# Completion tracking for the scatter of routed expert outputs, split over two semaphores by tile parity

A Trainium2 kernel in raw Bass, reviewed for correctness before it was run.

## The reference

~~~python
import numpy as np
import jax
import jax.numpy as jnp
def _softmax(x, axis=-1):
    return jax.nn.softmax(x, axis=axis)
def _gelu(x):
    return jax.nn.gelu(x, approximate=True)
def _silu(x):
    return jax.nn.silu(x)
def _sigmoid(x):
    return jax.nn.sigmoid(x)
def _layernorm(x, axis=-1, eps=1e-05):
    m = jnp.mean(x, axis=axis, keepdims=True)
    v = jnp.var(x, axis=axis, keepdims=True)
    return (x - m) / jnp.sqrt(v + eps)
def _scatter_add(tgt, idx, src, axis=0):
    return tgt.at[idx].add(src)
def _segment_sum(src, seg, n):
    return jax.ops.segment_sum(src, seg, n)
kernel_name = 'mk_prb_d1_jaxref_r8_d2275f'
def setup_inputs(seed: int=0):
    np.random.seed(seed)
    _w = jnp.asarray
    def _L0_attn_setup():
        import jax, jax.numpy as jnp
        import numpy as np
        B, S, E, H = (2, 256, 128, 8)
        DH = E // H
        F = DH // 2
        key = jax.random.key(seed)
        ks = jax.random.split(key, 7)
        sc = E ** (-0.5)
        return {'x': jax.random.normal(ks[0], (B, S, E), dtype=jnp.float32), 'Wq': jax.random.normal(ks[1], (E, E), dtype=jnp.float32) * sc, 'Wk': jax.random.normal(ks[2], (E, E), dtype=jnp.float32) * sc, 'Wv': jax.random.normal(ks[3], (E, E), dtype=jnp.float32) * sc, 'norm_w': jnp.ones((H, DH), dtype=jnp.float32), 'Wo': jax.random.normal(ks[4], (E, E), dtype=jnp.float32) * sc, 'bo': jnp.zeros((E,), dtype=jnp.float32), 'diff_weight': jnp.float32(0.2)}
    _L0_attn_in = _L0_attn_setup()
    def _L0_ffn_setup():
        import jax, jax.numpy as jnp
        import numpy as np
        D_MODEL, FF_DIM = (128, 256)
        N_SHARED, N_ROUTED, TOP_K = (1, 8, 2)
        BATCH, SEQ = (2, 256)
        key = jax.random.key(seed)
        ks = jax.random.split(key, 8)
        init = lambda k, shape: jax.random.normal(k, shape, jnp.float32) * 0.02
        x = jax.random.normal(ks[0], (BATCH, SEQ, D_MODEL), jnp.float32)
        Wg = init(ks[1], (D_MODEL, N_ROUTED))
        Ws1 = init(ks[2], (D_MODEL, FF_DIM))
        Ws3 = init(ks[3], (D_MODEL, FF_DIM))
        Ws2 = init(ks[4], (FF_DIM, D_MODEL))
        We1 = init(ks[5], (N_ROUTED, D_MODEL, FF_DIM))
        We3 = init(ks[6], (N_ROUTED, D_MODEL, FF_DIM))
        We2 = init(ks[7], (N_ROUTED, FF_DIM, D_MODEL))
        return {'x': x, 'Wg': Wg, 'Ws1': Ws1, 'Ws3': Ws3, 'Ws2': Ws2, 'We1': We1, 'We3': We3, 'We2': We2}
    _L0_ffn_in = _L0_ffn_setup()
    _d = {'L0_attn_x': _L0_attn_in['x'], 'L0_attn_Wq': _L0_attn_in['Wq'], 'L0_attn_Wk': _L0_attn_in['Wk'], 'L0_attn_Wv': _L0_attn_in['Wv'], 'L0_attn_norm_w': _L0_attn_in['norm_w'], 'L0_attn_Wo': _L0_attn_in['Wo'], 'L0_attn_bo': _L0_attn_in['bo'], 'L0_attn_diff_weight': _L0_attn_in['diff_weight'], 'L0_ffn_Wg': _L0_ffn_in['Wg'], 'L0_ffn_Ws1': _L0_ffn_in['Ws1'], 'L0_ffn_Ws3': _L0_ffn_in['Ws3'], 'L0_ffn_Ws2': _L0_ffn_in['Ws2'], 'L0_ffn_We1': _L0_ffn_in['We1'], 'L0_ffn_We3': _L0_ffn_in['We3'], 'L0_ffn_We2': _L0_ffn_in['We2']}
    _x0 = _d['L0_attn_x']
    _d['L0_attn_x'] = jax.random.normal(jax.random.fold_in(jax.random.key(seed), 1), (8, 512, 128), dtype=_x0.dtype)
    del _x0
    return _d
def reference(L0_attn_x, L0_attn_Wq, L0_attn_Wk, L0_attn_Wv, L0_attn_norm_w, L0_attn_Wo, L0_attn_bo, L0_attn_diff_weight, L0_ffn_Wg, L0_ffn_Ws1, L0_ffn_Ws3, L0_ffn_Ws2, L0_ffn_We1, L0_ffn_We3, L0_ffn_We2):
    def _L0_attn_ref(x, Wq, Wk, Wv, norm_w, Wo, bo, diff_weight):
        import jax, jax.numpy as jnp
        import numpy as np
        B, S, E, H = (2, 256, 128, 8)
        DH = E // H
        F = DH // 2
        b, s, e = x.shape
        qs = (x @ Wq.T).reshape(b, s, H, 2, F)
        ks_ = (x @ Wk.T).reshape(b, s, H, 2, F)
        vs = (x @ Wv.T).reshape(b, s, H, DH)
        scale = F ** (-0.5)
        scores = jnp.einsum('bqhif,bkhif->ibhqk', qs, ks_) * scale
        atts = jax.nn.softmax(scores, axis=-1)
        att = atts[0] - diff_weight * atts[1]
        o = jnp.einsum('bhqk,bkhe->bqhe', att, vs)
        eps = jnp.finfo(o.dtype).eps
        rms = jax.lax.rsqrt(jnp.mean(o * o, axis=(-2, -1), keepdims=True) + eps)
        normed = (o * rms * norm_w).reshape(b, s, e)
        return (normed @ Wo.T + bo) * (1.0 - diff_weight)
    def _L0_ffn_ref(x, Wg, Ws1, Ws3, Ws2, We1, We3, We2):
        import jax, jax.numpy as jnp
        import numpy as np
        D_MODEL, FF_DIM = (128, 256)
        N_SHARED, N_ROUTED, TOP_K = (1, 8, 2)
        BATCH, SEQ = (2, 256)
        B, S, d = x.shape
        E = Wg.shape[1]
        xf = x.reshape(-1, d)
        T = xf.shape[0]
        gates = jax.nn.sigmoid(xf @ Wg)
        vals, idx = jax.lax.top_k(gates, TOP_K)
        vals = vals / vals.sum(axis=-1, keepdims=True)
        w = jnp.zeros((T, E), x.dtype).at[jnp.arange(T)[:, None], idx].add(vals)
        shared = jax.nn.silu(xf @ Ws1) * (xf @ Ws3) @ Ws2
        h = jax.nn.silu(jnp.einsum('td,edf->tef', xf, We1)) * jnp.einsum('td,edf->tef', xf, We3)
        routed = jnp.einsum('tef,efd,te->td', h, We2, w)
        out = (shared + routed) / (N_SHARED + TOP_K)
        return out.reshape(B, S, d)
    x = L0_attn_x
    xn = _layernorm(x, axis=-1)
    x = x + _L0_attn_ref(xn, L0_attn_Wq, L0_attn_Wk, L0_attn_Wv, L0_attn_norm_w, L0_attn_Wo, L0_attn_bo, L0_attn_diff_weight) + _L0_ffn_ref(xn, L0_ffn_Wg, L0_ffn_Ws1, L0_ffn_Ws3, L0_ffn_Ws2, L0_ffn_We1, L0_ffn_We3, L0_ffn_We2)
    return x
_drawn_inputs = setup_inputs
def setup_inputs(seed=0):
    import zlib
    import numpy as np
    out = dict(_drawn_inputs(seed))
    spreads = {'L0_attn_norm_w': (1.0, 0.2), 'L0_attn_bo': (0.0, 0.1)}
    factors = {'L0_ffn_Wg': 8.0,
     'L0_ffn_Ws1': 8.0,
     'L0_ffn_Ws3': 8.0,
     'L0_ffn_Ws2': 8.0,
     'L0_ffn_We1': 8.0,
     'L0_ffn_We3': 8.0,
     'L0_ffn_We2': 8.0}
    for name, (base, spread) in spreads.items():
        noise = np.random.default_rng([zlib.crc32(name.encode()), seed]).standard_normal(out[name].shape)
        drawn = base * np.exp(spread * noise) if base else spread * noise
        out[name] = jnp.asarray(drawn.astype(out[name].dtype))
    for name, factor in factors.items():
        out[name] = (out[name] * factor).astype(out[name].dtype)
    return out
~~~

## The kernel before

This version failed with a semaphore race:

~~~text
SemaphoreRace: SP (I-310) waits for semaphore $186 y_scattered >= 32, which can be met by Pool (I-1474) (incremented it to 16), Pool (I-1477) (incremented it to 32) and also by Pool (I-1482) (incremented it to 48), Pool (I-1485) (incremented it to 64): on hardware the wait may pass after either.
~~~

Parts that the change does not touch are left out, as marked.

~~~python
import concourse.bass as bass
from concourse import mybir
from contextlib import ExitStack
def differential_attention_moe_block(
    nc: bass.Bass,
    x_in: bass.AP,
    wqkv: bass.AP,
    wo: bass.AP,
    norm_w: bass.AP,
    bo: bass.AP,
    diff_weight: bass.AP,
    wgate: bass.AP,
    wexp: bass.AP,
    out: bass.AP,
):
    f32 = mybir.dt.float32
    f32r = mybir.dt.float32r
    bf16 = mybir.dt.bfloat16
    i32 = mybir.dt.int32
    ALU = mybir.AluOpType
    ACT = mybir.ActivationFunctionType
    AX = mybir.AxisListType.X
    BATCH, SEQ, D = x_in.shape
    P = 128
    H, DH, MAPS = 8, 16, 2
    FD = DH // MAPS
    HM = H * MAPS
    E = wgate.shape[1]
    FF = 256
    FC = FF // P
    TOPK, SHARED = 2, 1
    QT = SEQ // P
    NT = BATCH * QT
    PARTS, BAND, STEP = 2, 64, 8
    TERMS = BAND - PARTS
    COLS = HM // 2
    HC = COLS // 2
    GROUPS = HM // 4
    QUADS = GROUPS * QT
    SLOTS = BATCH * QUADS
    SCALE = float(FD) ** -0.5
    LN_EPS, RMS_EPS = 1e-5, 2.0 ** -23
    VW, NP = 32, 8
    TOK = 256
    SH_TILES = BATCH * SEQ // TOK
    RT_TILES = BATCH * SEQ * TOPK // TOK + E - 1
    TILES = SH_TILES + RT_TILES
    ROWS = RT_TILES * TOK
    CMAX = BATCH * SEQ // TOK
    NW = 3
    POST = 6
    LEAD = 11
    SH_AT = [10 + 2 * i for i in range(SH_TILES)]
    RT_AT = [43 + 71 * r // (RT_TILES - 1) for r in range(RT_TILES)]
    TILE_AT = SH_AT + RT_AT
    LOAD_Y0 = RT_AT[-1] + 4
    COMBINE_AT = [LOAD_Y0 + 2 + b for b in range(BATCH - 1)]
    LN_AT = [None, None, 0, 1, 3, 4, 6, 7]
    PREFIX_AT = 14
# ... lines 60 to 62 left out
    W = D + 1
    NX = 4
    q_places, k_places = ((0, 4), (1, 5)), ((0, 1), (4, 5))
    TOKENS = BATCH * SEQ
    xs = nc.dram_tensor("xs", (ROWS, W), f32, kind="Internal").ap()
    yt = nc.dram_tensor("yt", (TOPK * TOKENS + P, D), f32, kind="Internal").ap()
# ... lines 69 to 77 left out
    with ctx:
        def sb(name, shape, dt=f32):
            return ctx.enter_context(nc.sbuf_tensor(name, shape, dt))
        def pb(name):
            return ctx.enter_context(nc.psum_tensor(name, [P, SEQ], f32))
        def sem(name):
            return ctx.enter_context(nc.semaphore(name))
# ... lines 85 to 100 left out
        wrt = [wrt_all[:, i * 3 * FF:(i + 1) * 3 * FF] for i in range(NW)]
        base = sb("base", [P, NT, D])
        xn = sb("xn", [P, NT, W])
        xT = sb("xT", [P, BATCH, SEQ])
        stats = sb("stats", [P, NT, 6])
        mv = sb("mv", [P, NT, 2])
        ve = sb("ve", [P, NT])
        rstd = sb("rstd", [P, NT])
        nbias = sb("nbias", [P, NT])
        qparts = sb("qparts", [P, PARTS, SEQ], f32r)
        kparts = sb("kparts", [P, PARTS, SEQ], f32r)
        qop = [sb(f"qop{i}", [P, COLS, SEQ], f32r) for i in range(2)]
        kop = [sb(f"kop{i}", [P, COLS, SEQ], f32r) for i in range(2)]
        vop = [sb(f"vop{i}", [P, QT, H, VW]) for i in range(2)]
        rowmax = [sb(f"rowmax{i}", [P, 2, HC, QT]) for i in range(2)]
        mparts = [sb(f"mparts{i}", [P, QT, PARTS, 2, HC], f32r) for i in range(2)]
        mres = [sb(f"mres{i}", [P, QT, 2, HC]) for i in range(2)]
        mrows = [sb(f"mrows{i}", [PARTS * 2 * HC, SEQ]) for i in range(2)]
        probs = sb("probs", [P, NP, SEQ])
        oT = [sb(f"oT{i}", [P, SEQ]) for i in range(2)]
        o_all = [sb(f"o_all{i}", [P, QT, 4, DH + 1]) for i in range(2)]
        o_inv = [sb(f"o_inv{i}", [P, QT, 4]) for i in range(2)]
        o_sc = [sb(f"o_sc{i}", [P, QT, 4, DH]) for i in range(2)]
        o_n = [sb(f"o_n{i}", [P, QT, D]) for i in range(2)]
        sq = sb("sq", [P, D])
        o_ss = sb("o_ss", [P, 3, QT])
        nT = sb("nT", [P, SEQ])
        xst = [sb(f"xst{i}", [P, 2, W]) for i in range(NX)]
        xsT = [sb(f"xsT{i}", [P, TOK]) for i in range(2)]
        tb = [sb(f"tb{i}", [P, FC, TOK]) for i in range(2)]
        ub = [sb(f"ub{i}", [P, FC, TOK]) for i in range(2)]
        hid = [sb(f"hid{i}", [P, FC, TOK]) for i in range(2)]
        ysb = [sb(f"ysb{i}", [P, 2, D]) for i in range(2)]
        def scratch(at, blocks):
            return wrt_all[:, at * NT * E:(at + blocks) * NT * E].rearrange("p (i e) -> p i e", e=E)
        eg, gate, hot1, hot2 = [scratch(i, 1) for i in range(4)]
        scan = [scratch(6, 2), scratch(4, 2)]
        pre = scratch(8, 1)
        cand = sb("cand", [P, NT, E])
        hot = sb("hot", [P, NT, E])
        rank = sb("rank", [P, E])
        tops = sb("tops", [P, 8, NT])
        wts = sb("wts", [P, TOPK, NT])
        step256 = sb("step256", [P, CMAX])
        cnt = sb("cnt", [P, E, CMAX])
        ecnt = [sb(f"ecnt{i}", [P, 2 * E]) for i in range(2)]
        ebase = sb("ebase", [P, E])
        jrow = sb("jrow", [1, RT_TILES])
        jge = sb("jge", [1, RT_TILES, E])
        jexp = sb("jexp", [1, RT_TILES])
        jidx = sb("jidx", [1, RT_TILES], i32)
        slot_i = sb("slot_i", [P, TOPK, NT], i32)
        gbuf = [(xn[:, :, 0:D] if b < BATCH // 2 else xT[:, :, :].rearrange("p b (t d) -> p (b t) d", d=D))
                [:, b % 4 * 8:b % 4 * 8 + 8, :].rearrange("p (k t) d -> p k t d", k=TOPK) for b in range(BATCH)]
        S = [pb(f"S{i}") for i in range(2)]
        ST = [pb(f"ST{i}") for i in range(2)]
        O = pb("O")
        F = [pb(f"F{i}") for i in range(3)]
        def st_bank(n):
            return ST[n % 2] if n < RING4 or n % 4 < 2 else S[n % 2]
        def s_bank(n):
            return S[n % 2] if n >= 4 * LEAD or n % 4 < 2 else ST[n % 2]
        s_x = [sem(f"x_loaded{b}") for b in range(BATCH)]
        s_wqkv, s_small, s_wsh = sem("wqkv_loaded"), sem("small_loaded"), sem("wsh_loaded")
        s_id, s_idb, s_const, s_half, s_wo = sem("ident_set"), sem("ident_b_set"), sem("const_steps"), sem("half_set"), sem("wo_scaled")
        s_pads, s_kone, s_ones, s_v0, s_tri = sem("op_zeroed"), sem("k_ones_set"), sem("ones_set"), sem("v_set"), sem("tri_set")
        s_pz, s_fill, s_rset = sem("zero_rows_set"), sem("xs_filled"), sem("route_consts")
        s_ln, s_rstd, s_nb, s_xn, s_bias = sem("ln_steps"), sem("rstd_ready"), sem("nbias_ready"), sem("xn_ready"), sem("bias_added")
        s_xT, s_xTc, s_z, s_eg = sem("xT_ready"), sem("xT_copied"), sem("z_ready"), sem("gate_exp")
        s_rt, s_pre, s_pc, s_sc = sem("route_steps"), sem("prefix_ready"), sem("prefix_copied"), sem("xs_scattered")
        s_q, s_k, s_v = sem("q_ready"), sem("k_ready"), sem("v_ready")
        s_q1, s_k1, s_qr, s_kr, s_vc = sem("q_hi"), sem("k_hi"), sem("q_lo"), sem("k_lo"), sem("v_copied")
        s_lay = [sem("op_half0"), sem("op_half1")]
        s_s, s_mx, s_ms, s_mT, s_mc = sem("s_ready"), sem("max_done"), sem("max_parts"), sem("mT_ready"), sem("m_copied")
        s_ml = [sem("m_rows0"), sem("m_rows1")]
        s_st, s_p, s_av, s_oe = sem("st_ready"), sem("probs_ready"), sem("av_done"), sem("O_copied")
        s_ot, s_oc, s_inv, s_un = sem("oT_ready"), sem("o_all_ready"), sem("o_inv_ready"), sem("unpack_steps")
        s_ss, s_rms, s_nT, s_nc, s_pj, s_pd = sem("ss_steps"), sem("rms_ready"), sem("nT_ready"), sem("nT_copied"), sem("proj_ready"), sem("proj_added")
        s_wl = [sem(f"w_loaded{i}") for i in range(NW)]
        s_xl = [sem(f"xs_loaded{i}") for i in range(NX)]
        s_xt, s_xtc = sem("xsT_ready"), sem("xsT_copied")
        s_h1, s_h3, s_th, s_u, s_hid = sem("h1_ready"), sem("h3_ready"), sem("tanh_ready"), sem("u_ready"), sem("hid_ready")
        s_y, s_ysh, s_yc = sem("y_ready"), sem("shared_added"), sem("y_copied")
        s_ids, s_ys = sem("row_ids_set"), sem("y_scattered")
        s_g = [sem(f"gathered{b}") for b in range(BATCH)]
        s_cmb, s_out = sem("combine_steps"), sem("out_stored")
        block = ctx.enter_context(nc.Block())
        LN_A = 9
        R_HOT, R_IDX, R_STEPS = 14, 38, 41
        R_DVE = {n: 40 + n if n < 14 else 54 + n - 14 for n in range(19)} | {
            24: 62, 25: 63, 34: 68, 35: 69, 36: 70, 37: 71, 38: 72, 39: 73, 40: 74}
        R_POOL = {n: 14 if n < 24 else 15 for n in (19, 20, 21, 22, 23, 26, 27, 28, 29, 30, 31, 32, 33)}
        def lay_part(engine, par, hf, src, parts, op, a, places):
            for r in places[a]:
                engine.dma_start(op[par][r::STEP, HC * hf:HC * hf + HC, :].bitcast(f32),
                                 parts[src, a, :].bitcast(f32)).then_inc(s_lay[hf], 16)
        @block.sync
        def _(sp):
            def load_x(b):
                sp.dma_start(base[:, QT * b:QT * b + QT, :], x_in[b].rearrange("(t p) d -> p t d", p=P)).then_inc(s_x[b], 16)
            def lay_q(b, hf):
                src = slice(64 * hf, 64 * hf + 64)
                sp.wait_ge(s_q1, b + 1)
                lay_part(sp, b % 2, hf, src, qparts, qop, 0, q_places)
                sp.wait_ge(s_qr, b + 1)
                lay_part(sp, b % 2, hf, src, qparts, qop, 1, q_places)
            def lay_k(b, hf):
                src = slice(64 * hf, 64 * hf + 64)
                sp.wait_ge(s_k1, b + 1)
                lay_part(sp, b % 2, hf, src, kparts, kop, 0, k_places)
                sp.wait_ge(s_kr, b + 1)
                lay_part(sp, b % 2, hf, src, kparts, kop, 1, k_places)
            def lay_half(b, hf):
                lay_q(b, hf)
                lay_k(b, hf)
            def lay_m(n):
                par, hf = n // 2 % 2, n % 2
                sp.wait_ge(s_mc, n + 1)
                for a in range(PARTS):
                    for h in range(2):
                        at, src = h * BAND + TERMS + a, (a * 2 + h) * HC
                        sp.dma_start(qop[par][at:at + 1, HC * hf:HC * hf + HC, :].bitcast(f32),
                                     mrows[n % 2][src:src + HC, :]).then_inc(s_ml[hf], 16)
            def load_tile(r):
                if r == 0:
                    sp.wait_ge(s_rt, R_STEPS)
                e = sp.value_load(jidx[0:1, r:r + 1], min_val=0, max_val=E - 1)
                if r >= NW:
                    sp.wait_ge(s_y, SH_TILES + r - NW + 1)
                sp.dma_start(wrt[r % NW][:, :], wexp[bass.ds(e, 1), :, :].rearrange("e p f -> (e p) f")).then_inc(s_wl[r % NW], 16)
                if r == 0:
                    sp.wait_ge(s_sc, 16 * TOPK * NT)
                if r >= NX:
                    sp.wait_ge(s_ys, 16 * 2 * (r - NX + 1))
                sp.dma_start(xst[r % NX][:, :, :], xs[TOK * r:TOK * r + TOK, :].rearrange("(p s) d -> p s d", s=2)).then_inc(s_xl[r % NX], 16)
            def load_y(b):
                if b == 0:
                    sp.wait_ge(s_ys, 16 * 2 * RT_TILES)
                    sp.wait_ge(s_xT, BATCH)
                if b == BATCH // 2:
                    sp.wait_ge(s_v, BATCH)
                    sp.wait_ge(s_h3, TILES)
                for k in range(TOPK):
                    at = TOKENS * k + SEQ * b
                    sp.dma_start(gbuf[b][:, k, :, :], yt[at:at + SEQ, :].rearrange("(t p) d -> p t d", p=P)).then_inc(s_g[b], 16)
            def store_out(n):
                if n < BATCH - 1:
                    sp.wait_ge(s_cmb, 8 * (n + 1))
                else:
                    sp.wait_ge(s_pd, QT * BATCH)
                sp.dma_start(out[n].rearrange("(t p) d -> p t d", p=P), base[:, QT * n:QT * n + QT, :]).then_inc(s_out, 16)
            load_x(0)
            sp.dma_start(wqkvT[:, :, :], wqkv).then_inc(s_wqkv, 16)
            load_x(1)
            sp.dma_start(wg[:, :], wgate).then_inc(s_small, 16)
            sp.dma_start(dw_col[:, :], diff_weight.partition_broadcast(P)).then_inc(s_small, 16)
            sp.dma_start(bo_row[:, :], bo.partition_broadcast(P)).then_inc(s_small, 16)
            sp.dma_start(nw_col[:, :], norm_w.rearrange("h (e o) -> (h e) o", o=1)).then_inc(s_small, 16)
            sp.dma_start(woT[:, :], wo).then_inc(s_small, 16)
            sp.dma_start(wsh[:, :], wexp[E]).then_inc(s_wsh, 16)
            load_x(2)
            sp.wait_ge(s_pads, 2)
            lay_q(0, 0)
            lay_half(0, 1)
            for b in range(3, BATCH):
                load_x(b)
            sp.wait_ge(s_ones, 1)
            sp.wait_ge(s_pads, 4)
            for i in range(2):
                for h in range(2):
                    at = h * BAND + TERMS
                    sp.dma_start(kop[i][at:at + PARTS, :, :].bitcast(f32),
                                 oT[0][0:PARTS, :].unsqueeze(1).to_broadcast([PARTS, COLS, SEQ])).then_inc(s_kone, 16)
            sp.wait_ge(s_pz, 1)
            sp.wait_ge(s_ids, 1)
            for slot in range(-LEAD, SLOTS + POST):
                b, s = slot // QUADS, slot % QUADS
                if s == 0 and 1 <= b + 1 < BATCH:
                    if b >= 1:
                        sp.wait_ge(s_st, 4 * QUADS * b)
                    lay_half(b + 1, 1)
                if s == 9 and 1 <= b + 2 < BATCH:
                    if b >= 0:
                        sp.wait_ge(s_st, 4 * (QUADS * b + 8))
                    lay_half(b + 2, 0)
                if s == 7 and 0 <= b < BATCH:
                    lay_m(2 * b + 1)
                if s == 15 and 0 <= b + 1 < BATCH:
                    lay_m(2 * (b + 1))
                if FILL0 <= slot < FILL0 + FILLS:
                    sp.dma_start(xs.rearrange("(p n r) d -> n p r d", p=P, n=FILLS)[slot - FILL0],
                                 xst[0][:, 0:1, :].to_broadcast([P, FILL_ROWS, W])).then_inc(s_fill, 16)
                r = routed(tile_at(slot + 3))
                if r is not None:
                    load_tile(r)
                if LOAD_Y0 <= slot < LOAD_Y0 + BATCH:
                    load_y(slot - LOAD_Y0)
                if slot - 1 in COMBINE_AT:
                    store_out(COMBINE_AT.index(slot - 1))
            store_out(BATCH - 1)
            sp.wait_ge(s_out, 16 * BATCH)
        def over(col, width):
            return col.unsqueeze(2).to_broadcast([col.shape[0], col.shape[1], width])
        @block.gpsimd
        def _(gp):
            G = nc.gpsimd
            G.memset(half[:, :], -0.5).then_inc(s_half, 1)
            G.memset(ident[:, :], 0.0).then_inc(s_id, 1)
            G.memset(ident_b[:, :], 0.0).then_inc(s_idb, 1)
            gp.wait_ge(s_id, 1)
            G.affine_select(out=ident[:, :], in_=ident[:, :], compare_op=ALU.not_equal, fill=1.0, base=0,
                            pattern=[[-1, P]], channel_multiplier=1).then_inc(s_id, 1)
            gp.wait_ge(s_idb, 1)
            G.affine_select(out=ident_b[:, :], in_=ident_b[:, :], compare_op=ALU.not_equal, fill=1.0, base=0,
                            pattern=[[-1, P]], channel_multiplier=1).then_inc(s_idb, 1)
            gp.wait_ge(s_half, 1)
            def ln_pow(b):
                gp.wait_ge(s_ln, LN_A * (b + 1))
                G.tensor_tensor(rstd[:, QT * b:QT * b + QT], ve[:, QT * b:QT * b + QT], half[:, :], ALU.pow).then_inc(s_rstd, 1)
            def normalise(b):
                gp.wait_ge(s_nb, b + 1)
                for i in range(QT * b, QT * b + QT):
                    G.tensor_scalar(xn[:, i, 0:D], base[:, i, :], rstd[:, i:i + 1], nbias[:, i:i + 1], ALU.mult, ALU.add).then_inc(s_xn, 1)
            def add_bias(b):
                if b == 0:
                    gp.wait_ge(s_const, 4)
                gp.wait_ge(s_xn, QT * (b + 1))
                rows = base[:, QT * b:QT * b + QT, :]
                G.tensor_tensor(rows, rows, bo_row[:, :].unsqueeze(1).to_broadcast([P, QT, D]), ALU.add).then_inc(s_bias, 1)
            def unpack(b, g):
                n = GROUPS * b + g
                gp.wait_ge(s_inv, n + 1)
                if n >= 2:
                    gp.wait_ge(s_un, 3 * (n - 1))
                odd = o_inv[n % 2][:, :, :].rearrange("p t (h i) -> p t h i", i=MAPS)[:, :, :, 1]
                G.tensor_scalar(odd, odd, ndw[:, 0:1], None, ALU.mult).then_inc(s_un, 1)
                gp.wait_ge(s_un, 3 * n + 1)
                G.tensor_tensor(o_sc[n % 2][:, :, :, :], o_all[n % 2][:, :, :, 0:DH],
                                o_inv[n % 2][:, :, :].unsqueeze(3).to_broadcast([P, QT, 4, DH]), ALU.mult).then_inc(s_un, 1)
                gp.wait_ge(s_un, 3 * n + 2)
                if g == 0 and b >= 2:
                    gp.wait_ge(s_nT, b - 1)
                    gp.wait_ge(s_ss, (QT + 1) * (b - 1))
                both = o_sc[n % 2][:, :, :, :].rearrange("p t (h i) e -> p t h i e", i=MAPS)
                G.tensor_tensor(o_n[b % 2][:, :, 2 * DH * g:2 * DH * (g + 1)].rearrange("p t (h e) -> p t h e", h=2),
                                both[:, :, :, 0, :], both[:, :, :, 1, :], ALU.add).then_inc(s_un, 1)
            def rms_pow(b):
                gp.wait_ge(s_ss, (QT + 1) * (b + 1))
                G.tensor_tensor(o_ss[:, 2, :], o_ss[:, 1, :], half[:, :], ALU.pow).then_inc(s_rms, 1)
            def row_ids(k):
                if k:
                    gp.wait_ge(s_sc, 16 * NT * k)
                G.iota(xn[:, :, D:W].bitcast(i32), pattern=[[P, NT], [0, 1]], base=TOKENS * k, channel_multiplier=1).then_inc(s_ids, 1)
            def scatter(n):
                k, i = n // NT, n % NT
                if n == 0:
                    gp.wait_ge(s_fill, 16 * FILLS)
                    gp.wait_ge(s_rt, R_IDX)
                    gp.wait_ge(s_xn, NT)
                if i == 0:
                    row_ids(k)
                    gp.wait_ge(s_ids, k + 2)
                G.indirect_dma_start(xs[:, :], bass.IndirectOffsetOnAxis(ap=slot_i[:, k, i:i + 1], axis=0),
                                     xn[:, i, :], None).then_inc(s_sc, 16)
            def scatter_y(r):
                gp.wait_ge(s_yc, r + 1)
                gp.wait_ge(s_xl[r % NX], 16 * (r // NX + 1))
                for i in range(2):
                    G.indirect_dma_start(yt[:, :], bass.IndirectOffsetOnAxis(ap=xst[r % NX][:, i, D:W].bitcast(i32), axis=0),
                                         ysb[r % 2][:, i, :], None).then_inc(s_ys, 16)
            def route(n):
                gp.wait_ge(s_rt, n)
                if n == 19:
                    gp.wait_ge(s_pc, 1)
                if 19 <= n < 24:
                    a, c, d = scan[(n - 19) % 2], scan[(n - 18) % 2], 1 << (n - 19)
                    G.tensor_tensor(c[:, NT:2 * NT, :], a[:, NT:2 * NT, :], a[:, NT - d:2 * NT - d, :], ALU.add).then_inc(s_rt, 1)
                if 26 <= n < 29:
                    a, c, d = ecnt[(n - 26) % 2], ecnt[(n - 25) % 2], 1 << (n - 26)
                    G.tensor_tensor(c[:, E:2 * E], a[:, E:2 * E], a[:, E - d:2 * E - d], ALU.add).then_inc(s_rt, 1)
                if n == 29:
                    G.tensor_scalar(ebase[:, :], ecnt[1][:, E - 1:2 * E - 1], float(TOK), None, ALU.mult).then_inc(s_rt, 1)
                if n == 30:
                    G.tensor_tensor(cand[:, :, :], scan[1][:, NT - 1:2 * NT - 1, :],
                                    ebase[:, :].unsqueeze(1).to_broadcast([P, NT, E]), ALU.add).then_inc(s_rt, 1)
                if n == 31:
                    G.tensor_tensor(cand[:, :, :], pre[:, :, :], cand[:, :, :], ALU.add).then_inc(s_rt, 1)
                if n == 32:
                    G.tensor_tensor(hot1[:, :, :], hot1[:, :, :], cand[:, :, :], ALU.mult).then_inc(s_rt, 1)
                if n == 33:
                    G.tensor_tensor(hot2[:, :, :], hot2[:, :, :], cand[:, :, :], ALU.mult).then_inc(s_rt, 1)
            G.memset(qop[0][:, :, :].bitcast(f32), 0.0).then_inc(s_pads, 1)
            ln_pow(0)
            G.memset(tri[:, :], 0.0).then_inc(s_tri, 1)
            G.memset(ones_w[:, :], 1.0).then_inc(s_tri, 1)
            ln_pow(1)
            gp.wait_ge(s_tri, 2)
            G.affine_select(out=tri[:, :], in_=tri[:, :], compare_op=ALU.is_ge, fill=1.0, base=0,
                            pattern=[[-1, P]], channel_multiplier=1).then_inc(s_tri, 1)
            for i in range(2):
                G.memset(vop[i][:, :, :, :], 0.0).then_inc(s_v0, 1)
            gp.wait_ge(s_v0, 2)
            for i in range(2):
                G.memset(vop[i][:, :, :, DH:DH + 1], 1.0).then_inc(s_v0, 1)
            G.memset(qop[1][:, :, :].bitcast(f32), 0.0).then_inc(s_pads, 1)
            G.memset(kop[1][:, :, :].bitcast(f32), 0.0).then_inc(s_pads, 1)
            G.memset(xst[0][:, 0, 0:D], 0.0).then_inc(s_pz, 1)
            G.iota(xst[0][:, 0, D:W].bitcast(i32), pattern=[[0, 1]], base=TOPK * TOKENS, channel_multiplier=1).then_inc(s_ids, 1)
            add_bias(0)
            add_bias(1)
            G.iota(step256[:, :], pattern=[[TOK, CMAX]], base=0, channel_multiplier=0,
                   allow_small_or_imprecise_dtypes=True).then_inc(s_rset, 1)
            G.iota(jrow[:, :], pattern=[[1, RT_TILES]], base=0, channel_multiplier=0,
                   allow_small_or_imprecise_dtypes=True).then_inc(s_rset, 1)
            for i in range(2):
                G.memset(scan[i][:, 0:NT, :], 0.0).then_inc(s_rset, 1)
                G.memset(ecnt[i][:, 0:E], 0.0).then_inc(s_rset, 1)
            gp.wait_ge(s_rset, 6)
            scat = 0
            for slot in range(-LEAD, SLOTS + POST):
                b, s = slot // QUADS, slot % QUADS
                x = norm_at(slot)
                if x is not None:
                    ln_pow(x)
                    normalise(x)
                    add_bias(x)
                if s == 2 and 1 <= b:
                    unpack(b - 1, 3)
                if s == 3 and 1 <= b:
                    rms_pow(b - 1)
                if s in (6, 10, 14) and 0 <= b < BATCH:
                    unpack(b, (s - 6) // 4)
                for n in range(R_STEPS):
                    if R_POOL.get(n) == slot:
                        route(n)
                if slot >= SCAT0:
                    for _ in range(3):
                        if scat < TOPK * NT:
                            scatter(scat)
                            scat += 1
                r = routed(tile_at(slot - 3))
                if r is not None:
                    scatter_y(r)
        @block.scalar
        def _(act):
            A = nc.scalar.activation
            def normalise(b):
                act.wait_ge(s_nb, b + 1)
                for i in range(QT * b, QT * b + QT):
                    A(xn[:, i, 0:D], base[:, i, :], ACT.Identity, bias=nbias[:, i:i + 1], scale=rstd[:, i:i + 1]).then_inc(s_xn, 1)
            def copy_xT(b):
                act.wait_ge(s_xT, b + 1)
                A(xT[:, b, :], (ST[1] if b == 1 else F[0])[:, :], ACT.Copy).then_inc(s_xTc, 1)
            def copy_q(b):
                act.wait_ge(s_q, b + 1)
                if b >= 1:
                    act.wait_ge(s_lay[0], 16 * 8 * b)
                    act.wait_ge(s_lay[1], 16 * 8 * b)
                A(qparts[:, 0, :], F[1 if b == 0 else 2][:, :], ACT.Copy).then_inc(s_q1, 1)
            def copy_k(b):
                act.wait_ge(s_k, b + 1)
                if b >= 1:
                    act.wait_ge(s_lay[0], 16 * 8 * b)
                    act.wait_ge(s_lay[1], 16 * 8 * b)
                A(kparts[:, 0, :], F[2][:, :], ACT.Copy).then_inc(s_k1, 1)
            def copy_v(b):
                act.wait_ge(s_v, b + 1)
                if b == 0:
                    act.wait_ge(s_v0, 4)
                A(vop[b % 2][:, :, :, 0:DH], F[2][:, :].rearrange("p (t h e) -> p t h e", t=QT, h=H), ACT.Copy).then_inc(s_vc, 1)
            def copy_m(n):
                act.wait_ge(s_mT, n + 1)
                if n >= 2:
                    act.wait_ge(s_ml[n % 2], 64 * (n // 2))
                A(mrows[n % 2][:, :], F[2][0:PARTS * 2 * HC, :], ACT.Copy).then_inc(s_mc, 1)
            def copy_O(b, g):
                n = GROUPS * b + g
                act.wait_ge(s_av, QT * (n + 1))
                if n >= 2:
                    act.wait_ge(s_ot, n - 1)
                if n == 0:
                    act.wait_ge(s_kone, 64)
                A(oT[n % 2][:, :], O[:, :], ACT.Copy).then_inc(s_oe, 1)
            def copy_o(b, g):
                n = GROUPS * b + g
                act.wait_ge(s_ot, n + 1)
                if n >= 2:
                    act.wait_ge(s_un, 3 * (n - 2) + 2)
                A(o_all[n % 2][:, :, :, :], F[2][:, :].rearrange("p (t j c) -> p t j c", t=QT, j=4)[:, :, :, 0:DH + 1],
                  ACT.Copy).then_inc(s_oc, 1)
            def copy_nT(b):
                act.wait_ge(s_nT, b + 1)
                if b >= 1:
                    act.wait_ge(s_pj, b)
                A(nT[:, :], F[2][:, :], ACT.Copy).then_inc(s_nc, 1)
            def copy_xsT(r):
                act.wait_ge(s_xt, r + 1)
                if r >= 2:
                    act.wait_ge(s_h3, SH_TILES + r - 1)
                A(xsT[r % 2][:, :], F[0][:, 0:TOK], ACT.Copy).then_inc(s_xtc, 1)
            def tanh_half(j):
                act.wait_ge(s_h1, j + 1)
                if j >= 2:
                    act.wait_ge(s_u, j - 1)
                A(tb[j % 2][:, :, :].rearrange("p c t -> p (c t)"), F[0][:, :], ACT.Tanh, scale=0.5).then_inc(s_th, 1)
            def copy_y(r):
                act.wait_ge(s_y, SH_TILES + r + 1)
                if r >= 2:
                    act.wait_ge(s_ys, 16 * 2 * (r - 1))
                A(ysb[r % 2][:, :, :].rearrange("p s d -> p (s d)"), F[2][:, 0:TOK], ACT.Copy).then_inc(s_yc, 1)
            def exp_tile(slot, k):
                n = 4 * slot + k
                act.wait_ge(s_st, n + 1)
                if n >= NP:
                    act.wait_ge(s_av, slot - 1)
                A(probs[:, n % NP, :], st_bank(n)[:, :], ACT.Exp, scale=SCALE).then_inc(s_p, 1)
            def gate_exp(b0, b1, bank):
                act.wait_ge(s_z, b1)
                A(eg[:, QT * b0:QT * b1, :].rearrange("p i e -> p (i e)"), bank[:, 0:(b1 - b0) * QT * E], ACT.Exp, scale=-1.0).then_inc(s_eg, 1)
            def copy_prefix():
                act.wait_ge(s_pre, 1)
                act.wait_ge(s_rset, 6)
                A(wrt_all[:, 7 * NT * E:9 * NT * E], F[0][:, :], ACT.Copy).then_inc(s_pc, 1)
            normalise(0)
            copy_xT(0)
            normalise(1)
            copy_q(0)
            copy_k(0)
            act.wait_ge(s_pads, 2)
            act.wait_ge(s_k1, 1)
            lay_part(act, 0, 0, slice(0, 64), kparts, kop, 0, k_places)
            copy_xT(1)
            act.wait_ge(s_kr, 1)
            lay_part(act, 0, 0, slice(0, 64), kparts, kop, 1, k_places)
            gate_exp(0, 2, O)
            for slot in range(-LEAD, SLOTS + POST):
                b, s = slot // QUADS, slot % QUADS
                r = routed(tile_at(slot - 2))
                if r is not None:
                    copy_y(r)
                j = tile_at(slot - 1)
                if j is not None:
                    tanh_half(j)
                for k in range(4):
                    if 0 <= slot < SLOTS:
                        exp_tile(slot, k)
                    if k == 1:
                        if s % 4 == 0 and slot >= 4 and slot <= SLOTS:
                            copy_O((slot - 4) // QUADS, (slot - 4) // 4 % GROUPS)
                        if s == 1 and b >= 1:
                            copy_o(b - 1, 3)
                        if s == 3 and b >= 1:
                            copy_nT(b - 1)
                        if s in (5, 9, 13) and 0 <= b < BATCH:
                            copy_o(b, (s - 5) // 4)
                        if s == 6 and 0 <= b < BATCH:
                            copy_m(2 * b + 1)
                        if s == 14 and 0 <= b + 1 < BATCH:
                            copy_m(2 * (b + 1))
                        if s == 7 and 1 <= b + 2 < BATCH:
                            copy_q(b + 2)
                        if s == 8 and 1 <= b + 2 < BATCH:
                            copy_k(b + 2)
                        if s == 10 and 0 <= b + 1 < BATCH:
                            copy_v(b + 1)
                        x = norm_at(slot - 2)
                        if x is not None:
                            gate_exp(x, x + 1, F[1])
                        x = norm_at(slot - 1)
                        if x is not None:
                            copy_xT(x)
                        r = routed(tile_at(slot))
                        if r is not None:
                            copy_xsT(r)
                        if slot == PREFIX_AT:
                            copy_prefix()
        @block.vector
        def _(dve):
            V = nc.vector
            def ln_stats(b):
                dve.wait_ge(s_x[b], 16)
                for t in range(QT):
                    V.bn_stats(out=stats[:, QT * b + t, :], in_=base[:, QT * b + t, :]).then_inc(s_ln, 1)
                for t in range(QT):
                    dve.wait_ge(s_ln, LN_A * b + t + 1)
                    V.bn_aggr(out=mv[:, QT * b + t, :], in_=stats[:, QT * b + t, :]).then_inc(s_ln, 1)
                dve.wait_ge(s_ln, LN_A * b + 2 * QT)
                V.tensor_scalar(ve[:, QT * b:QT * b + QT], mv[:, QT * b:QT * b + QT, 1], LN_EPS, None, ALU.add).then_inc(s_ln, 1)
            def ln_bias(b):
                dve.wait_ge(s_rstd, b + 1)
                V.scalar_tensor_tensor(out=nbias[:, QT * b:QT * b + QT], in0=mv[:, QT * b:QT * b + QT, 0], scalar=-1.0,
                                       in1=rstd[:, QT * b:QT * b + QT], op0=ALU.mult, op1=ALU.mult).then_inc(s_nb, 1)
# ... lines 593 to 598 left out
            def route(n):
# ... lines 600 to 645 left out
                if n == 38:
                    V.tensor_tensor(jge[:, :, :], over(jrow[:, :], E),
                                    ecnt[1][0:1, E:2 * E].unsqueeze(1).to_broadcast([1, RT_TILES, E]), ALU.is_ge).then_inc(s_rt, 1)
                if n == 25:
                    V.reduce_sum(ecnt[0][:, E:2 * E], cnt[:, :, :], AX).then_inc(s_rt, 1)
# ... lines 651 to 805 left out
        def _(pe):
# ... lines 807 to 928 left out
            def do_xsT(r):
                bank = claim(0, s_xtc, r + 1)
                pe.wait_ge(s_xl[r % NX], 16 * (r // NX + 1))
                for i in range(2):
                    last = tr(bank[:, i * P:(i + 1) * P], xst[r % NX][:, i, 0:D], ident[:, :])
                last.then_inc(s_xt, 1)
            def up(j, side):
# ... lines 936 to 1021 left out
def kernel(**inputs):
# ... lines 1023 to 1043 left out
    for name, value in laid.items():
        a = np.ascontiguousarray(value)
        arrays[f"in_{name}"] = a
        args.append(nc.dram_tensor(f"in_{name}", a.shape, mybir.dt.from_np(a.dtype), kind="ExternalInput").ap())
    args.append(nc.dram_tensor("out_x", x.shape, mybir.dt.float32, kind="ExternalOutput").ap())
# ... lines 1049 to 1052 left out
~~~

## The change

Each routed tile of 256 rows sends its result to `yt` with two indirect DMAs from the Pool queue. One shared count could be advanced by neighbouring tiles in flight, so a threshold did not identify the tile that had landed. The change keeps one semaphore per `ysb` buffer, chosen by `r % 2`. The waits that free `ysb`, that free `xst` and that precede the read of `yt` are restated as per-parity counts.

~~~diff
--- before.py
+++ after.py
@@ -180,9 +180,10 @@
         s_xl = [sem(f"xs_loaded{i}") for i in range(NX)]
         s_xt, s_xtc = sem("xsT_ready"), sem("xsT_copied")
         s_h1, s_h3, s_th, s_u, s_hid = sem("h1_ready"), sem("h3_ready"), sem("tanh_ready"), sem("u_ready"), sem("hid_ready")
         s_y, s_ysh, s_yc = sem("y_ready"), sem("shared_added"), sem("y_copied")
-        s_ids, s_ys = sem("row_ids_set"), sem("y_scattered")
+        s_ids = sem("row_ids_set")
+        s_ys = [sem(f"y_scattered{i}") for i in range(2)]
         s_g = [sem(f"gathered{b}") for b in range(BATCH)]
         s_cmb, s_out = sem("combine_steps"), sem("out_stored")
         block = ctx.enter_context(nc.Block())
         LN_A = 9
@@ -230,13 +231,14 @@
                 sp.dma_start(wrt[r % NW][:, :], wexp[bass.ds(e, 1), :, :].rearrange("e p f -> (e p) f")).then_inc(s_wl[r % NW], 16)
                 if r == 0:
                     sp.wait_ge(s_sc, 16 * TOPK * NT)
                 if r >= NX:
-                    sp.wait_ge(s_ys, 16 * 2 * (r - NX + 1))
+                    sp.wait_ge(s_ys[r % 2], 32 * ((r - NX) // 2 + 1))
                 sp.dma_start(xst[r % NX][:, :, :], xs[TOK * r:TOK * r + TOK, :].rearrange("(p s) d -> p s d", s=2)).then_inc(s_xl[r % NX], 16)
             def load_y(b):
                 if b == 0:
-                    sp.wait_ge(s_ys, 16 * 2 * RT_TILES)
+                    for i in range(2):
+                        sp.wait_ge(s_ys[i], 32 * ((RT_TILES + 1 - i) // 2))
                     sp.wait_ge(s_xT, BATCH)
                 if b == BATCH // 2:
                     sp.wait_ge(s_v, BATCH)
                     sp.wait_ge(s_h3, TILES)
@@ -366,9 +368,9 @@
                 gp.wait_ge(s_yc, r + 1)
                 gp.wait_ge(s_xl[r % NX], 16 * (r // NX + 1))
                 for i in range(2):
                     G.indirect_dma_start(yt[:, :], bass.IndirectOffsetOnAxis(ap=xst[r % NX][:, i, D:W].bitcast(i32), axis=0),
-                                         ysb[r % 2][:, i, :], None).then_inc(s_ys, 16)
+                                         ysb[r % 2][:, i, :], None).then_inc(s_ys[r % 2], 16)
             def route(n):
                 gp.wait_ge(s_rt, n)
                 if n == 19:
                     gp.wait_ge(s_pc, 1)
@@ -505,9 +507,9 @@
                 A(tb[j % 2][:, :, :].rearrange("p c t -> p (c t)"), F[0][:, :], ACT.Tanh, scale=0.5).then_inc(s_th, 1)
             def copy_y(r):
                 act.wait_ge(s_y, SH_TILES + r + 1)
                 if r >= 2:
-                    act.wait_ge(s_ys, 16 * 2 * (r - 1))
+                    act.wait_ge(s_ys[r % 2], 32 * (r // 2))
                 A(ysb[r % 2][:, :, :].rearrange("p s d -> p (s d)"), F[2][:, 0:TOK], ACT.Copy).then_inc(s_yc, 1)
             def exp_tile(slot, k):
                 n = 4 * slot + k
                 act.wait_ge(s_st, n + 1)
~~~

## The check

The check is the build for the chip, then a run in the instruction-level simulator with its race detector on. The run must end, and the outputs must be finite and agree with the reference within bounds. The ways it can end:

A. it passes
B. a data race: two accesses to the same memory (SBUF, PSUM or DRAM) that nothing orders, a PSUM bank conflict among them
C. a semaphore race: a wait that different increments can meet, or an increment or clear that is not ordered with a wait and can change what the wait sees
D. deadlock or hang: instructions wait on each other for ever, whether the build finds the cycle, the simulator stops, or the run times out
E. NaN or inf turns up in an output or on the way
F. wrong values: finite, but they differ from the reference by more than the check allows
G. a read of memory that was never written or still holds another tile's data, or an access out of bounds
H. the build refuses the kernel: no space, an operand or instruction that the hardware rules do not allow, or a check of the builder such as low-precision accumulation
I. the chip stops the program with an error

## The review, before the run

**Increments.** `scatter_y(r)` issues two DMAs, each with `.then_inc(s_ys[r % 2], 16)`, so a tile adds 32 to its parity's semaphore. RT_TILES = 8·512·2/256 + 7 = 39. The even semaphore ends at 20·32 = 640 and the odd one at 19·32 = 608.

**One tile in flight per semaphore.** Pool issues tile r after `gp.wait_ge(s_yc, r + 1)`. Before that, ACT's `copy_y(r)` waited `s_ys[r % 2] >= 32 * (r // 2)`.
- For r = 2 the threshold is 32 (tile 0), for r = 3 it is 32 (tile 1), and for r = 4 it is 64 (tiles 0 and 2).
- Tile r's increments therefore follow every earlier increment of the same semaphore. A threshold of 32k needs both DMAs of each of the first k tiles of that parity.
- This closes the reported race. The Trainium skill's "DMA: Bandwidth & Descriptors" asks for one semaphore per slot in flight, and this is that arrangement.

**`xst` reuse.** SP's `load_tile(r)` waits `32 * ((r - NX) // 2 + 1)`.
- r = 4 and r = 5 need 32, and r = 6 needs 64, which is tiles 0 and 2.
- NX = 4 is even, so r and r-4 share a parity and the wait covers the tile whose ids lie in that buffer.
- PE's read of the old `xst` precedes that tile's y and its scatter, so it is ordered too.

**`ysb` reuse.** It has two buffers, and `copy_y(r)` waits for tile r-2. Safe.

**Final read of `yt`.** `32 * ((RT_TILES + 1 - i) // 2)` gives 32·20 for i = 0 and 32·19 for i = 1. Both equal the totals, so the wait neither hangs nor passes early.

**Deadlock.** `RT_AT` steps by 1 or 2, and four tiles span at least 7 slots.
- SP waits at slot A[r]-3 for a scatter at A[r-4]+3, which is at most A[r]-4.
- ACT waits at A[r]+2 for a scatter at A[r-2]+3, which is at most A[r].
- No wait points forward in the slot schedule.

**Remaining uses of the old name.** Every visible use is indexed: SP twice, Pool once, ACT once. The omitted DVE and PE code has no evident reason to wait on it. A leftover scalar use would fail the build. One more semaphore is added to roughly 97 that started near $100, which stays below 256.

**Other DMA counts.**
- `s_sc` is waited at 16·NT before the second id pass and at the full total by SP.
- `s_xl` has one load per buffer generation, and the next load waits for the scatter.
- `s_ml` and `s_lay` reach multiples of 64 and 128 behind producer waits.

**Layout.** Tile row 2p+i is partition p, half i, in `xst` and in `ysb`, and column p of half i in the transposed bank. The ids are k·TOKENS + 128·i + p, which matches `"(t p) d -> p t d"` in `load_y`.

**Least trusted place: padding rows.** The fill gives each block of 78 consecutive `xs` rows the same id, `TOPK * TOKENS + p`.
- A padded 256-row tile therefore names only four or five dump rows.
- Its even rows go out with i = 0 and its odd rows with i = 1, so two unordered DMAs write the same rows of `yt`. Neighbouring tiles can overlap there too.
- The reported race involves tiles 0 and 1, which are probably full, so that failure says little about this case.
- The values do no harm: `load_y` reads only `yt[0:8192]`, and zero rows give zero outputs.
- It fails only if the detector resolves scatter destinations to real rows and rejects write against write. Whole-tensor tracking would probably have objected earlier to the concurrent `xs` scatters.

**Numerics.** No arithmetic changes. Stages after the earlier stop, the combine and the stores, keep their waits.

Chances: A 0.62, B 0.17, C 0.08, D 0.03, E 0.01, F 0.04, G 0.02, H 0.02, I 0.01.

Forecast: A

## The result

The version failed with a data race.

~~~text
RaceCondition: Single-core race (core 0)
WRITE(yt) without proper synchronization with prior op WRITE(yt) that updates y_scattered0 to 80, but this WRITE only waited on y_scattered0 >= 64. Both are SDMA packets (numbered per (queue, engine) ring, over the whole run, in the order their producers registered them): prior is packets on SWDGE queue 0 (qPoolDynamic) engines 7,8,9,10 (#72 on engine 0); current is packets on SWDGE queue 0 (qPoolDynamic) engines 6,7,8,9,10 (#73 on engine 0): the two DMAs spray these bytes over their engines differently (or the simulator does not know which engine moves which byte of one of them, as for a DMA  [cut]
Prior Instruction I-1516 :  PL DMACopy out=[dt.float32@yt_set:[[128, 8320], [1, 128]]] in=[dt.float32@ysb0_set:[[256, 128], [1, 128]], dt.int32@xst0_set+128:[[258, 128], [1, 1]], R[Pool_last_index_1514]] queue=qPoolDynamic mode=Copy oob_is_err=True cce_op=AluOpType.bypass single_packet=False ant_dge_precooked=False  update:S[y_scattered0]+=16
Current Instruction I-1519 :  PL DMACopy out=[dt.float32@yt_set:[[128, 8320], [1, 128]]] in=[dt.float32@ysb0_set+128:[[256, 128], [1, 128]], dt.int32@xst0_set+257:[[258, 128], [1, 1]], R[Pool_last_index_1517]] queue=qPoolDynamic mode=Copy oob_is_err=True cce_op=AluOpType.bypass single_packet=False ant_dge_precooked=False  update:S[y_scattered0]+=16
~~~

## The repair

A later version passed the same check. Against the failing version:

~~~diff
--- before.py
+++ after.py
@@ -47,19 +47,19 @@
     TILES = SH_TILES + RT_TILES
     ROWS = RT_TILES * TOK
     CMAX = BATCH * SEQ // TOK
     NW = 3
     POST = 6
     LEAD = 11
     SH_AT = [10 + 2 * i for i in range(SH_TILES)]
     RT_AT = [43 + 71 * r // (RT_TILES - 1) for r in range(RT_TILES)]
     TILE_AT = SH_AT + RT_AT
-    LOAD_Y0 = RT_AT[-1] + 4
+    LOAD_Y0 = RT_AT[-1] + 5
     COMBINE_AT = [LOAD_Y0 + 2 + b for b in range(BATCH - 1)]
     LN_AT = [None, None, 0, 1, 3, 4, 6, 7]
     PREFIX_AT = 14
     SCAT0 = 18
     FILL0, FILLS, FILL_ROWS = 2, 13, 6
     RING4 = 4 * (SLOTS - LEAD)
     W = D + 1
     NX = 4
     q_places, k_places = ((0, 4), (1, 5)), ((0, 1), (4, 5))
@@ -226,24 +226,23 @@
                 if r == 0:
                     sp.wait_ge(s_rt, R_STEPS)
                 e = sp.value_load(jidx[0:1, r:r + 1], min_val=0, max_val=E - 1)
                 if r >= NW:
                     sp.wait_ge(s_y, SH_TILES + r - NW + 1)
                 sp.dma_start(wrt[r % NW][:, :], wexp[bass.ds(e, 1), :, :].rearrange("e p f -> (e p) f")).then_inc(s_wl[r % NW], 16)
                 if r == 0:
                     sp.wait_ge(s_sc, 16 * TOPK * NT)
                 if r >= NX:
-                    sp.wait_ge(s_ys[r % 2], 32 * ((r - NX) // 2 + 1))
+                    sp.wait_ge(s_ys[1], 16 * (r - NX + 1))
                 sp.dma_start(xst[r % NX][:, :, :], xs[TOK * r:TOK * r + TOK, :].rearrange("(p s) d -> p s d", s=2)).then_inc(s_xl[r % NX], 16)
             def load_y(b):
                 if b == 0:
-                    for i in range(2):
-                        sp.wait_ge(s_ys[i], 32 * ((RT_TILES + 1 - i) // 2))
+                    sp.wait_ge(s_ys[1], 16 * RT_TILES)
                     sp.wait_ge(s_xT, BATCH)
                 if b == BATCH // 2:
                     sp.wait_ge(s_v, BATCH)
                     sp.wait_ge(s_h3, TILES)
                 for k in range(TOPK):
                     at = TOKENS * k + SEQ * b
                     sp.dma_start(gbuf[b][:, k, :, :], yt[at:at + SEQ, :].rearrange("(t p) d -> p t d", p=P)).then_inc(s_g[b], 16)
             def store_out(n):
                 if n < BATCH - 1:
@@ -358,24 +357,28 @@
                 if n == 0:
                     gp.wait_ge(s_fill, 16 * FILLS)
                     gp.wait_ge(s_rt, R_IDX)
                     gp.wait_ge(s_xn, NT)
                 if i == 0:
                     row_ids(k)
                     gp.wait_ge(s_ids, k + 2)
                 G.indirect_dma_start(xs[:, :], bass.IndirectOffsetOnAxis(ap=slot_i[:, k, i:i + 1], axis=0),
                                      xn[:, i, :], None).then_inc(s_sc, 16)
-            def scatter_y(r):
-                gp.wait_ge(s_yc, r + 1)
-                gp.wait_ge(s_xl[r % NX], 16 * (r // NX + 1))
-                for i in range(2):
-                    G.indirect_dma_start(yt[:, :], bass.IndirectOffsetOnAxis(ap=xst[r % NX][:, i, D:W].bitcast(i32), axis=0),
-                                         ysb[r % 2][:, i, :], None).then_inc(s_ys[r % 2], 16)
+            def scatter_y(r, i):
+                if i == 0:
+                    gp.wait_ge(s_yc, r + 1)
+                    gp.wait_ge(s_xl[r % NX], 16 * (r // NX + 1))
+                    if r:
+                        gp.wait_ge(s_ys[1], 16 * r)
+                else:
+                    gp.wait_ge(s_ys[0], 16 * (r + 1))
+                G.indirect_dma_start(yt[:, :], bass.IndirectOffsetOnAxis(ap=xst[r % NX][:, i, D:W].bitcast(i32), axis=0),
+                                     ysb[r % 2][:, i, :], None).then_inc(s_ys[i], 16)
             def route(n):
                 gp.wait_ge(s_rt, n)
                 if n == 19:
                     gp.wait_ge(s_pc, 1)
                 if 19 <= n < 24:
                     a, c, d = scan[(n - 19) % 2], scan[(n - 18) % 2], 1 << (n - 19)
                     G.tensor_tensor(c[:, NT:2 * NT, :], a[:, NT:2 * NT, :], a[:, NT - d:2 * NT - d, :], ALU.add).then_inc(s_rt, 1)
                 if 26 <= n < 29:
                     a, c, d = ecnt[(n - 26) % 2], ecnt[(n - 25) % 2], 1 << (n - 26)
@@ -434,21 +437,22 @@
                     unpack(b, (s - 6) // 4)
                 for n in range(R_STEPS):
                     if R_POOL.get(n) == slot:
                         route(n)
                 if slot >= SCAT0:
                     for _ in range(3):
                         if scat < TOPK * NT:
                             scatter(scat)
                             scat += 1
-                r = routed(tile_at(slot - 3))
-                if r is not None:
-                    scatter_y(r)
+                for i in (1, 0):
+                    r = routed(tile_at(slot - 3 - i))
+                    if r is not None:
+                        scatter_y(r, i)
         @block.scalar
         def _(act):
             A = nc.scalar.activation
             def normalise(b):
                 act.wait_ge(s_nb, b + 1)
                 for i in range(QT * b, QT * b + QT):
                     A(xn[:, i, 0:D], base[:, i, :], ACT.Identity, bias=nbias[:, i:i + 1], scale=rstd[:, i:i + 1]).then_inc(s_xn, 1)
             def copy_xT(b):
                 act.wait_ge(s_xT, b + 1)
@@ -502,19 +506,19 @@
                 A(xsT[r % 2][:, :], F[0][:, 0:TOK], ACT.Copy).then_inc(s_xtc, 1)
             def tanh_half(j):
                 act.wait_ge(s_h1, j + 1)
                 if j >= 2:
                     act.wait_ge(s_u, j - 1)
                 A(tb[j % 2][:, :, :].rearrange("p c t -> p (c t)"), F[0][:, :], ACT.Tanh, scale=0.5).then_inc(s_th, 1)
             def copy_y(r):
                 act.wait_ge(s_y, SH_TILES + r + 1)
                 if r >= 2:
-                    act.wait_ge(s_ys[r % 2], 32 * (r // 2))
+                    act.wait_ge(s_ys[1], 16 * (r - 1))
                 A(ysb[r % 2][:, :, :].rearrange("p s d -> p (s d)"), F[2][:, 0:TOK], ACT.Copy).then_inc(s_yc, 1)
             def exp_tile(slot, k):
                 n = 4 * slot + k
                 act.wait_ge(s_st, n + 1)
                 if n >= NP:
                     act.wait_ge(s_av, slot - 1)
                 A(probs[:, n % NP, :], st_bank(n)[:, :], ACT.Exp, scale=SCALE).then_inc(s_p, 1)
             def gate_exp(b0, b1, bank):
                 act.wait_ge(s_z, b1)
~~~

## Which parts matter

Each of these was run through the same check:

- the repair without its part at lines 56 to 56 (from `LOAD_Y0 = RT_AT[-1] + 4`) of the failing version: passed the check
- the repair without its part at lines 235 to 235 (from `sp.wait_ge(s_ys[r % 2], 32 * ((r - NX) // 2 + 1))`) of the failing version: passed the check
- the repair without its part at lines 511 to 511 (from `act.wait_ge(s_ys[r % 2], 32 * (r // 2))`) of the failing version: passed the check
- only the part of the repair at lines 235 to 235 (from `sp.wait_ge(s_ys[r % 2], 32 * ((r - NX) // 2 + 1))`) of the failing version: failed with a semaphore race ("SemaphoreRace: SP (I-310) waits for semaphore $187 y_scattered1 >= 16, which can be met by Pool (I-1483) (incremented it to 16) and also by Pool (I-1486) (incremented it to 32): on hardware the wait may pass after either.")
- only the part of the repair at lines 511 to 511 (from `act.wait_ge(s_ys[r % 2], 32 * (r // 2))`) of the failing version: failed with a semaphore race ("SemaphoreRace: Activation (I-2772) waits for semaphore $187 y_scattered1 >= 16, which can be met by Pool (I-1483) (incremented it to 16) and also by Pool (I-1486) (incremented it to 32): on hardware the wait may pass after either.")
- the repair without its part at lines 239 to 240 (from `for i in range(2):`) of the failing version: deadlocked ("DeadlockException: Deadlock detected! / simulate(): machine quiescent with 13 timeline(s) still parked — deadlock: /   core 0 I-1027: parked on SemWait { wait: SyncWait { sync_type: semaphore, id: 186, ant_name: Some("y_scattered0"), wait_mode: sem_ge_imm, wait_value: Some(640), wait_reg: None }, receive_overhead_ns: 0 }")

## Why

**Fault.** `scatter_y(r)` issues two indirect DMAs in `for i in range(2):` with no wait between them. Both write `yt`, and both increment `s_ys[r % 2]`. The change made the counts unambiguous but, like the version before it, which has the same loop, gave the second DMA no order behind the first.

**Counting out the message.** A tile adds 32 to its parity's semaphore.
- The even semaphore stands at 64 after tiles 0 and 2, so the DMA that raises it to 80 is tile 4, i = 0.
- The operands agree: `xst0` and `ysb0` fit r = 4. Offsets +128 (D) and +257 (W + D) in `xst0` are the id columns of halves 0 and 1. The current DMA, I-1519, is therefore tile 4, i = 1.
- The "only waited" value of 64 is `copy_y(4)`: `32 * (r // 2)` = 64, reaching Pool through `gp.wait_ge(s_yc, r + 1)`. It covers tiles 0 and 2 and says nothing about I-1516.

**Why the destinations meet.** Real ids (k·TOKENS + token) are unique, so a shared row must be a padding row.
- ROWS = 39·256 = 9984 = 128·13·6. The fill therefore gives 78 consecutive `xs` rows the one id `TOPK * TOKENS` + p.
- The even rows of a padded stretch go out with i = 0 and the odd rows with i = 1, to the same `yt` row.
- Tile 4 covers rows 1024 to 1279, which are fill blocks 13 to 16.
- The pairs of tiles 0 to 3 were issued in the same unordered way and drew no report, which fits a detector that works by real rows.

**What cures it.** The rewritten `scatter_y(r, i)` chains every scatter behind the one before.
- i = 1 waits `s_ys[0]` >= 16·(r + 1), which is its own tile's first half.
- i = 0 waits `s_ys[1]` >= 16·r, which is the previous tile's second half.

Each semaphore now belongs to a half and has one increment outstanding. This is real completion order, not a silenced check, and its price is serial scatters.

The call loop `for i in (1, 0):` puts tile r-1's second half before tile r's first half when both fall in one slot. The reverse order would make Pool wait for a DMA that it issues later (not run).

**What goes with it.** The single wait in `load_y` is needed because the semaphores changed meaning. Each now ends at 39·16 = 624, and the old code waits for 640. Without that part SP parks on `y_scattered0` at 640, as the deadlock run shows.

**What is not needed for the check.** Three parts could each be left out and the check still passed.
- `LOAD_Y0`.
- The wait at line 235. Under the new semaphores the old expression equals the new threshold for odd r. For even r it waits for one more first half, which itself follows the needed second half.
- The wait at line 511, for the same reason.

Either of the last two alone, on the parity semaphores, fails. A threshold of 16 on `y_scattered1` can be met by either DMA of tile 1.

**Not settled.** The message is cut and does not name the rows. The new waits inside `scatter_y` were not tried apart from each other. No run shows whether scatters of neighbouring tiles also collided, although the failing version did not order tile 4 behind tile 3 either.

## On a chip

Probably no harm to the result. The Trainium skill's "DMA: Bandwidth & Descriptors" says nothing orders DMAs across engines, so which write lands last in a shared row is open, but the only visible reader, `load_y`, stops at row 8191 and the padding ids start at `TOPK * TOKENS` = 8192. This rests on the code and on the inference that the rows which met are padding rows; no chip run is shown.

## The review in hindsight

The review named the cause and chose another letter. Under "Least trusted place: padding rows" it wrote that "two unordered DMAs write the same rows of `yt`", which is the reported race, yet forecast A with 0.17 on B.

What went wrong was the low weight put on this condition: "It fails only if the detector resolves scatter destinations to real rows and rejects write against write." Both conditions were left as open odds.

The next sentence, on the unordered `xs` scatters, argued against whole-tensor tracking and so in favour of real rows. The second condition was already in the check's terms: two accesses to the same memory that nothing orders is a data race.

"The values do no harm" closes wrong values (F), not a race. The review had already called the two DMAs of the `for i in range(2):` loop unordered; what remained was to conclude B.

The arithmetic on thresholds, totals and buffer reuse was right. Its remark that tiles 0 and 1 were probably full, so the earlier failure said little about this case, also fits the run.

## What to carry to other kernels

When a semaphore is split to make its counts unambiguous, check separately that the DMAs behind it are ordered wherever they write the same bytes; a count that covers a pair does not order the pair. For an indirect scatter, list the duplicate destinations, padding rows included: a row that nobody reads can still be reported as a write-write race, as it most likely was here, and no semaphore wait can order duplicates inside one DMA. Two DMAs on one queue that write the same bytes are not ordered by issue, so the second must wait for the first's completion, here through its semaphore. When a semaphore changes meaning, recompute every final total: here 640 became 624 and the old wait hung.
